# A change to a kernel

A Trainium2 kernel in raw Bass. Each change is traced through the code before it is run; then its result is given, and at the end why.

## The inputs

From the reference program:

~~~python
kernel_name = 'mk_conv_seq_d4_conv_nchw64_r4_4caf64'
~~~

The reference program's inputs, by name, type and shape:

~~~text
x: float32 [8, 16, 64, 64]
L0_conv_gn_w: float32 [16]
L0_conv_gn_b: float32 [16]
L0_conv_gate_w: float32 [16, 16]
L0_conv_gate_b: float32 [16]
L0_conv_upd_w: float32 [16, 16]
L0_conv_upd_b: float32 [16]
L1_conv_w1: float32 [96, 16]
L1_conv_g1: float32 [96]
L1_conv_b1: float32 [96]
L1_conv_m1: float32 [96]
L1_conv_v1: float32 [96]
L1_conv_wd: float32 [96, 1, 3, 3]
L1_conv_g2: float32 [96]
L1_conv_b2: float32 [96]
L1_conv_m2: float32 [96]
L1_conv_v2: float32 [96]
L1_conv_we: float32 [8, 16, 96]
L1_conv_g3: float32 [16]
L1_conv_b3: float32 [16]
L1_conv_m3: float32 [16]
L1_conv_v3: float32 [16]
L1_conv_wr: float32 [8, 16]
L1_conv_br: float32 [8]
L2_conv_w1: float32 [16, 16, 3, 3]
L2_conv_b1: float32 [16]
L2_conv_ow1: float32 [18, 16, 3, 3]
L2_conv_ob1: float32 [18]
L2_conv_g1: float32 [16]
L2_conv_be1: float32 [16]
L2_conv_w2: float32 [16, 16, 3, 3]
L2_conv_b2: float32 [16]
L2_conv_ow2: float32 [18, 16, 3, 3]
L2_conv_ob2: float32 [18]
L2_conv_g2: float32 [16]
L2_conv_be2: float32 [16]
L3_conv_centers1: float32 [16, 144]
L3_conv_gamma1: float32 [16]
L3_conv_beta1: float32 [16]
L3_conv_centers2: float32 [16, 144]
L3_conv_gamma2: float32 [16]
L3_conv_beta2: float32 [16]
~~~

## The kernel

This version passes the check below. Parts that the changes do not touch are left out, as marked.

~~~python
from contextlib import ExitStack
import numpy as np
import concourse.bass as bass
from concourse import mybir
F32 = mybir.dt.float32
I32 = mybir.dt.int32
BF16 = mybir.dt.bfloat16
ALU = mybir.AluOpType
ACT = mybir.ActivationFunctionType
AX = mybir.AxisListType
P = 128
B, C, H, W = 8, 16, 64, 64
N = H * W
CH = 512
NCH = N // CH
PIECE = N // 4
CR = CH // W
HID, NT = 96, B * 96 // P
Q = 32
NG3 = HID // Q
NGRP = B * NG3
E = 8
K = 9
PW = W + 2
PADN = PW * PW
XW = W + 4
XN = XW * XW
BLK = 16
BR = H // BLK
BPX = BR * W
QW = 16
NBK = 6
X0 = [0, 11, 22, 33, 44, 54]
WB = [11, 11, 10]
NU = len(WB)
HALO = 3
XQ = W + 2 * HALO
SLOTS = 4
NB = H // SLOTS
KR = K * SLOTS
ER = KR + 3
TW = 22
SX = W // 2
NM = NB // 2
GR = 2 * SLOTS
MROWS = GR + 2
KP = 16
ZROWS = 12
NCHUNK = NB // 2
CHUNKS = [(8 * c + 1 if c else 0, min(8 * c + 9, H)) for c in range(NCHUNK)]
CHUNK_ROWS = 9
XLIM, YLIM, XMID = 1.5, 1.0, 0.5
EPS = 1e-5
D2_EPS = 1e-12
REACH = 67
SPAN = REACH + 1
NG = 5
VEC = {}
# ... lines 59 to 65 left out
NVEC = sum(w for _, w in VEC.values())
WREP = {}
# ... lines 68 to 71 left out
NWREP = sum(w for _, w in WREP.values())
TENSOR_HALVES = ((0, 0), (1, 0), (1, 1), (2, 0), (3, 0), (4, 0), (4, 1), (5, 0), (5, 1))
VECTOR_HALVES = ((0, 1), (2, 1), (3, 1))
BLOCKS = (((1, 0), (1, 1)), ((2, 0), (2, 1)), ((3, 0), (3, 1)), ((4, 0), (4, 1)), ((5, 0), (5, 1)), (), (), (), ())
ROUTE_STEP, MIX_STEP = 7, 8
FIRST_TAP, SECOND_TAP = 3, 6
CONST = {}
# ... lines 79 to 81 left out
    CONST[name] = (sum(w for _, w in CONST.values()), width)
NCONST = sum(w for _, w in CONST.values())
# ... lines 84 to 86 left out
    def put(name, value):
        o, w = CONST[name]
        c[:, o:o + w] = value
# ... lines 90 to 112 left out
def build(nc, x, const, entries, vectors, weights, offset_weights, hidden_weights, out):
    with ExitStack() as ctx:
        SIZE = 53200
        arena = ctx.enter_context(nc.sbuf_tensor("arena", [P, SIZE], F32))
        taken = [0]
        def place(width, at=None):
            if at is None:
                at = taken[0]
                taken[0] += width
            assert at + width <= SIZE, (at, width)
            return at
        def ap(at, dims, p0=0, pn=P):
            return bass.AP(arena, at + p0 * SIZE, [[SIZE, pn]] + [list(d) for d in dims])
        def cols(at, n, p0=0, pn=P):
            return ap(at, [[1, n]], p0, pn)
        CON = place(NCONST)
        VE = place(NVEC)
        WR = place(NWREP)
        def con(name, i=0, n=None):
            o, w = CONST[name]
            return cols(CON + o + i, w if n is None else n)
        def vec(name, i=0, n=1, pn=P):
            o, _ = VEC[name]
            return cols(VE + o + i, n, 0, pn)
        SMALL = place(720)
        small_at = [SMALL]
        def small(n):
            small_at[0] += n
            assert small_at[0] <= SMALL + 720
            return small_at[0] - n
        MATS = place(2 * P + NT * P + NGRP * Q + NT * K * Q)
        W_GATE, W_UPD, W_HID = MATS, MATS + P, MATS + 2 * P
        W_OUT = W_HID + NT * P
        W_WIDE = place(4 * Q)
        W_DIAG = W_OUT + NGRP * Q
        W_MIX = MATS + 2 * K * Q
        W_GATE_X, W_UPD_X = W_DIAG, W_DIAG + P
        W_CONV = [MATS, W_DIAG]
        W_S64 = [W_OUT, W_DIAG + 2 * K * Q]
        assert 2 * K * Q <= (2 + NT) * P and K * 64 <= NGRP * Q and 2 * K * Q + K * 64 <= NT * K * Q
        BIG = taken[0]
        T_HID = [place(N) for _ in range(NT)]
        T_PAD = [place(PADN) for _ in range(4)]
        XIN = place(N)
        INS = ER * W
        GS = ER * TW
        RING = 3
        IN = BIG
        INK = 2 * KR * W
        IN_AT = (IN, IN + 2 * INS, IN + 2 * INS + INK)
        assert (NB - 1) % 3 == 0
        G = IN_AT[2] + INK
        YA = G + RING * 3 * GS
        XA = YA + N
        assert T_PAD[0] <= XA and XA + XN <= T_PAD[3]
        SAMP = XA + XN
        SPAR = 2 * GR * K * SX
        SR = GR * K * SX
        SE = SAMP + 2 * SPAR
        ZB = SE + 2 * 3 * SX
        ZROW = NBK * 64
        ZC = ZB + ZROWS * ZROW
        ZCB = CHUNK_ROWS * C
        ZCS = NBK * ZCB
        place(0, ZC + 2 * ZCS)
        XT = SAMP
        RAW = YA
        D1 = SAMP + SPAR
        NATS = 4 * CH
        assert 8 * CH <= SPAR and 2 * NATS <= min(N, SPAR)
        PROJ = T_PAD[3] + PADN - 2 * CH
        xt_d = nc.dram_tensor("columns", [2, XQ, 4, H, C], F32, kind="Internal").ap()
        off_d = nc.dram_tensor("offsets", [2, B * KP, H, W], F32, kind="Internal").ap()
        batch_d = nc.dram_tensor("offsets_by_batch", [B, NB, 2 * INS], F32, kind="Internal").ap()
        flag_d = nc.dram_tensor("reach", [P, 8], F32, kind="Internal").ap()
        psum = ctx.enter_context(nc.psum_tensor("psum", [P, 8, CH], F32))
        def ps(bank, off, n, pn=P):
            return psum[0:pn, bank, off:off + n]
        def ps_q(quadrant, bank):
            return psum[quadrant * Q:(quadrant + 1) * Q, bank, 0:CH]
        def ps_t(half, bank, off, n):
            return psum[half * 64:(half + 1) * 64, bank, off:off + n]
        def ap_ps(bank, dims, off=0):
            return bass.AP(psum, bank * CH + off, [[8 * CH, P]] + [list(d) for d in dims])
        def sem(name):
            return ctx.enter_context(nc.semaphore(name))
# ... lines 199 to 230 left out
        s_tp = sem("columns_turned")
        s_xta, s_xtv = sem("columns_copied_by_scalar"), sem("columns_copied_by_vector")
        s_xs = [sem("first_columns_stored"), sem("other_columns_stored")]
        s_zc = [sem("even_windows_loaded"), sem("odd_windows_loaded")]
        s_zv, s_za = sem("window_rows_spread_by_vector"), sem("window_rows_spread_by_scalar")
        s_cv, s_cve = sem("offset_products_ready"), sem("offsets_written")
        s_d1 = sem("offsets_bounded")
        s_ds = [sem(f"bounded_offsets_stored_{m}") for m in range(4)]
        s_in = [[sem(f"{axis}_offsets_loaded_{i}_of_three") for axis in "xy"] for i in range(3)]
        s_ar = [sem(f"offsets_arranged_{i}_of_four") for i in range(4)]
        s_u, s_nd, s_g = sem("offset_distances_ready"), sem("y_terms_ready"), sem("tent_products_ready")
        s_un, s_se = sem("samples_ready"), sem("samples_copied")
        s_ct, s_yc, s_yd = sem("rows_contracted"), sem("rows_copied"), sem("shared_rows_added")
        s_am, s_fd, s_fb = sem("reach_ready"), sem("reach_stored"), sem("reach_loaded")
        s_red = sem("chunk_reach_ready")
        s_rw, s_ro, s_rs, s_rp = (sem("far_weights_ready"), sem("far_offsets_spread"), sem("far_samples_ready"),
                                  sem("far_products_ready"))
        s_any, s_fc = sem("farthest_known"), sem("far_chain")
        s_nrm = sem("normed_relu_ready")
        s_dw3, s_cz = sem("distance_weights_ready"), sem("second_padding_cleared")
        s_sq, s_box = sem("squares_ready"), sem("box_sums_ready")
        s_dp, s_d2, s_dist = sem("distance_products_ready"), sem("squared_distances_ready"), sem("distances_ready")
        s_hp, s_ha, s_hv = sem("border_rows_moved"), sem("borders_by_scalar"), sem("borders_by_vector")
        s_x3, s_x3v = sem("second_input_by_scalar"), sem("second_input_by_vector")
        s_fin, s_res = sem("final_sums_ready"), sem("results_ready")
        block = ctx.enter_context(nc.Block())
        def conv_bank(m):
            return 4 if m % 2 == 0 else 0
        HALF = N // 2
        HALF_ROWS = H // 2 + 2
        def dw_bank(step):
            return 0 if (len(TENSOR_HALVES) - 1 - step) % 2 == 0 else 4
        def blocks_before(step):
            return 2 + sum(len(blocks) for blocks in BLOCKS[:step])
        XR = T_HID[4]
        WIDE = [(t, pair, half) for t, half in VECTOR_HALVES for pair in range(4)
                if any(n // (2 * NG3) == pair for n in range(4 * t, 4 * t + 4))]
        assert len(WIDE) <= 4
        def spread_pair(pair, half):
            return XR + (2 * pair + half) * CH
        STAT, MV, GV, NC_ = small(6 * NCH), small(4), small(4), small(4)
        ROUT = small(max(B, C))
        XSP = small(NCH)
        W_XS = small(B)
        BN = small(3 * NT)
        B2Q = small(2 * NG3)
        GB, GBN, UB = small(1), small(1), small(1)
        NBV = 2 * NT + 1 + NG3
        BV = small(NBV)
        BT2 = small(NT)
        S3, B3 = small(1), small(1)
        WDS = small(NT * K)
        XS = small(1)
        FM = small(4 * 4 * 8)
        FMAX = small(8)
        OB = small(2)
        OBQ = small(4)
        COUNT = small(1)
        ENTRY = small(6)
        LAST = small(1)
        C2 = small(2)
        T0, T1, T2, T3, T4, T5 = T_HID
        FSEL, FW = IN_AT[2], IN_AT[2] + P
        FO = FW + P
        FN = FO + 2 * BPX
        FTY, FTX, FROW, FACC = (FN + (2 + i) * BPX for i in range(4))
        FSUM = G
        FCONV = FSUM + 2 * K
        assert FACC + BPX <= G and FCONV + 2 * K * P <= YA
        FALL = IN_AT[1]
        FKEY = FALL + P * 8
        FHIT = FKEY + K * BLK
        FATTR = FHIT + K * BLK
        FREACH = FATTR + 6 * K * BLK
        FNUMBER = FREACH + 2 * K * BLK
        FTAP = FNUMBER + K * BLK
        assert FNUMBER + 5 * K * BLK <= IN_AT[2]
        REGION = 2 * CR
        RP = REGION + 2
        PAIRN = RP * PW
# ... lines 311 to 316 left out
        W_DT = [place(K * P, MATS), place(K * P, SAMP)]
        JUNK = [MATS + K * P, SAMP + K * P]
        assert (K + 2) * P <= (2 + NT) * P + NGRP * Q
        SPLIT = PW // 2 + 1
        def xa_rows(ch):
            return ap(XA + (ch * CR + 2) * XW + 2, [[XW, CR], [1, W]])
        def pad_rows(buf, row, col):
            return ap(buf + row * PW + col, [[PW, CR], [1, W]])
        def loaded(eng, at, low, high):
            return eng.value_load(cols(at, 1, 0, 1).bitcast(I32), min_val=low, max_val=high)
        def in_rows(n):
            return ER if n in (0, NB - 1) else KR
        def in_at(n, axis):
            return IN_AT[n % 3] + axis * in_rows(n) * W
        def in_count(L, n):
            return 64 * ((NB + 2 - n % 3) // 3 * L + n // 3 + 1)
        def arranged(L, n):
            return 32 * ((14 if n % 4 in (0, 3) else 12) * L + 3 * (n // 4 + 1) + (2 if n % 4 == 0 or n == NB - 1 else 0))
        def g_at(unit, d):
            return G + (unit % RING * 3 + d) * GS
        def z_at(row, blk):
            return ZB + (row - 1) % ZROWS * ZROW + blk * 64
        def fresh_rows(n):
            return (0 if n == 0 else SLOTS * n + 1), min(SLOTS * n + SLOTS + 1, H)
        def window_rows(n):
            first, end = fresh_rows(n)
            c = next(c for c, (a, b) in enumerate(CHUNKS) if a <= first < b)
            return c, ((0, 1), (1, end)) if n == 0 else ((first, end),)
        def spread_views(c, a, b, i):
            return (ap(z_at(a, 0) + i * C, [[64, NBK], [ZROW, b - a], [1, C]]),
                    ap(ZC + c % 2 * ZCS + (a - CHUNKS[c][0]) * C, [[ZCB, NBK], [C, b - a], [1, C]]))
        def spread_part(eng, c, a, b, i):
            return eng.tensor_scalar(*spread_views(c, a, b, i), con("image4", i, 1), None, ALU.mult)
        def turned_rows(g_, r, step):
            return (ap(XT + (4 * g_ + r) * C, [[step * C, 2], [H // 2 * C, B], [1, C]]),
                    ap_ps(g_, [[step * P, 2], [C, B], [1, C]], r * P))
        def row_parts(bank, s, rho, y, rows):
            return ((ap(YA + y * W + WB[0] * s, [[W, rows], [TW, 2], [1, WB[0]]]),
                     ap_ps(bank, [[SX, rows], [WB[0], 2], [1, WB[0]]], rho * SX)),
                    (ap(YA + y * W + 2 * TW + WB[2] * s, [[W, rows], [1, WB[2]]]),
                     ap_ps(bank, [[SX, rows], [1, WB[2]]], rho * SX + 2 * WB[0])))
        UNITS = NB * NU
        @block.sync
        def _(sp):
            for i in range(4):
                sp.dma_start(cols(XIN + i * PIECE, PIECE),
                             x.rearrange("b c h w -> (b c) (h w)")[:, i * PIECE:(i + 1) * PIECE]
                             ).then_inc(s_x[i], 16)
            sp.dma_start(cols(CON, NCONST), const).then_inc(s_const, 16)
            sp.dma_start(cols(VE, NVEC), vectors).then_inc(s_vec, 16)
            sp.dma_start(cols(WR, NWREP), weights).then_inc(s_wrep, 16)
            sp.dma_start(cols(W_HID, NT * P), hidden_weights).then_inc(s_hw, 16)
            sp.wait_ge(s_padz, 1)
            for first in (0, W + HALO):
                for r in range(2):
                    sp.dma_start(bass.AP(xt_d.tensor, (r * XQ + first) * 4 * H * C, [[H * C, 4 * HALO], [1, H * C]]),
                                 cols(T_PAD[3], H * C, 0, 4 * HALO)).then_inc(s_zp, 16)
            for pair in (0, 2):
                for ch in range(NCH):
                    sp.wait_ge(s_xsum, ch + 1)
                    sp.dma_start(cols(spread_pair(pair, ch // 4), CH, Q * (ch % 4), Q),
                                 cols(XIN + ch * CH, CH, Q * pair, Q)
                                 ).then_inc(s_xr0[ch // 4] if pair == 0 else s_xr2, 16)
            def store_offsets(L, m):
                sp.wait_ge(s_d1, 4 * L + m + 1)
                for axis in range(2):
                    for h in range(2):
                        sp.dma_start(bass.AP(off_d.tensor, axis * B * KP * N + (2 * m + h) * CH,
                                             [[N, 2 * KP], [2 * KP * N, 4], [1, CH]]),
                                     ap(D1 + m % 2 * NATS, [[CH, 4], [1, CH]], 64 * axis + Q * h, Q)
                                     ).then_inc(s_ds[m], 16)
            def arrange_batch(L, n):
# ... lines 389 to 391 left out
                elif L == 1:
                    sp.wait_ge(s_u, NB)
                def taps(ky, at, step, row, rows):
                    for axis in range(2):
                        sp.dma_start(bass.AP(batch_d.tensor, (2 * n * ER + axis * in_rows(n)) * W + at,
                                             [[2 * NB * INS, B], [step, 3], [1, rows * W]]),
                                     bass.AP(off_d.tensor, (axis * B * KP + 3 * (ky + 1)) * N + row * W,
                                             [[KP * N, B], [N, 3], [1, rows * W]])).then_inc(s_ar[n % 4], 16)
                for ky in (-1, 0, 1):
                    row = SLOTS * n - ky
# ... lines 402 to 445 left out
        def _(dve):
            v = nc.vector
            count = [0]
            def link(ins):
                count[0] += 1
                ins.then_inc(s_v, 1)
                dve.wait_ge(s_v, count[0])
            def chunk_stats(src, ch):
                return v.bn_stats(cols(STAT + 6 * ch, 6), cols(src + ch * CH, CH))
            def channel_stats(shift=None):
                link(v.bn_aggr(cols(MV, 2), cols(STAT, 6 * NCH)))
                if shift is not None:
                    link(v.tensor_tensor(cols(MV, 1), cols(MV, 1), shift, ALU.add))
                v.scalar_tensor_tensor(cols(MV + 1, 1), cols(MV, 1), cols(MV, 1), cols(MV + 1, 1), ALU.mult,
                                       ALU.add).then_inc(s_stat, 1)
# ... lines 461 to 494 left out
            def by_image(at, name, width):
                o, _ = CONST["same_image"]
                return v.tensor_tensor(ap(at, [[width, B], [1, width]]),
                                       ap(WR + WREP[name][0], [[0, B], [1, width]]),
                                       ap(CON + o, [[C, B], [0, width]]), ALU.mult)
# ... lines 500 to 547 left out
            def clip_hidden(t, half):
                first, end = (0, HALF_ROWS) if half == 0 else (HALF_ROWS, PW)
                dve.wait_ge(s_relu, NCH * t + (5 if half == 0 else NCH))
                part = cols(T_PAD[t % 4] + first * PW, (end - first) * PW)
                v.tensor_scalar(part, part, 6.0, None, ALU.min).then_inc(s_clip, 1)
            def clip_depthwise(step):
                t, half = TENSOR_HALVES[step]
                dve.wait_ge(s_dwa, 4 * step + 4)
                part = cols(T_HID[t] + half * HALF, HALF)
                v.tensor_scalar(part, part, 6.0, None, ALU.min).then_inc(s_hid, 1)
# ... lines 558 to 570 left out
            def pool_channels():
                dve.wait_ge(s_xsum, NCH)
                link(v.tensor_reduce(cols(XS, 1), cols(XSP, NCH), AX.X, ALU.add))
                v.tensor_scalar(cols(W_XS, B), ap(CON + CONST["same_image"][0], [[C, B]]), cols(XS, 1), None,
                                ALU.mult).then_inc(s_pool_w, 1)
            def spread_routing():
                dve.wait_ge(s_rsig, 1)
                v.tensor_tensor(ap(W_MIX, [[C, B], [1, C]]), ap(CON + CONST["same_channel"][0], [[0, B], [1, C]]),
                                ap(ROUT, [[1, B], [0, C]]), ALU.mult).then_inc(s_mixw, 1)
# ... lines 580 to 623 left out
            def copy_columns(L, g_):
                dve.wait_ge(s_tp, 8 * L + g_ + 1)
                v.tensor_copy(*turned_rows(g_, 0, 3))
                v.tensor_scalar(*turned_rows(g_, 1, 1), -1.0, None, ALU.mult).then_inc(s_xtv, 1)
            def bound_offsets(L, m):
                dve.wait_ge(s_cve, 16 * L + 4 * m + 4)
                if m >= 2:
                    dve.wait_ge(s_ds[m - 2], 64 * (L + 1))
                raw, d1 = RAW + m % 2 * NATS, D1 + m % 2 * NATS
                link(v.tensor_scalar(cols(d1, NATS), cols(raw, NATS), con("minus_limit"), con("limit"), ALU.max,
                                     ALU.min))
                v.tensor_tensor(ap(d1, [[W, 4 * 8], [1, W]], 0, 64), ap(d1, [[W, 4 * 8], [1, W]], 0, 64),
                                ap(CON + CONST["ramp"][0], [[0, 4 * 8], [1, W]], 0, 64), ALU.add).then_inc(s_d1, 1)
            def reach(L, m):
                ins = v.tensor_reduce(cols(FM + m * 32, 32), ap(RAW + m % 2 * NATS, [[W, 32], [1, W]]), AX.X, ALU.max,
                                      apply_absolute_value=True)
                ins.then_inc(s_red, 1)
                if m == 3:
                    dve.wait_ge(s_red, 4 * (L + 1))
                    v.tensor_reduce(cols(FMAX, 8), ap(FM, [[1, 8], [8, 16]]), AX.X, ALU.max).then_inc(s_am, 1)
            def batch(L, n):
# ... lines 645 to 648 left out
                for u in range(NU):
                    unit = NU * n + u
                    part = lambda at: ap(at + u * TW, [[W, rows], [1, 2 * WB[u]]])
                    term = lambda d: ap(g_at(unit, d), [[TW, rows], [1, 2 * WB[u]]])
                    dve.wait_ge(s_nd, UNITS * L + unit + 1)
                    for odd in range(2):
                        own = ap(g_at(unit, 1) + odd * TW, [[2 * TW, KR // 2], [1, 2 * WB[u]]])
                        v.scalar_tensor_tensor(own, own, 1.0, ap(tx + odd * W + u * TW, [[2 * W, KR // 2], [1, 2 * WB[u]]]),
                                               ALU.subtract, ALU.mult, reverse0=(odd == 1))
                    v.scalar_tensor_tensor(term(0), part(ty), 0.0, part(tx), ALU.max, ALU.mult)
                    v.scalar_tensor_tensor(term(2), part(ty), 0.0, part(tx), ALU.min, ALU.mult).then_inc(s_g, 1)
            def spread_windows(L, n):
                c, parts = window_rows(n)
                dve.wait_ge(s_zc[c % 2], 64 * (NCHUNK // 2 * L + c // 2 + 1))
                dve.wait_ge(s_un, UNITS * L + NU * max(n - 1, 0))
                for a, b in parts:
                    for i in range(2):
                        ins = spread_part(v, c, a, b, i)
                ins.then_inc(s_zv, 1)
            def add_shared_rows(L, j):
                dve.wait_ge(s_yc, NM * L + j + 1)
                for s in range(2):
                    for own, new in row_parts(4 + 2 * (j % 2) + s, s, 0, GR * j - 1, 2):
                        ins = v.tensor_tensor(own, own, new, ALU.add)
                ins.then_inc(s_yd, 1)
            def far_link(ins, last=False):
                ins.then_inc(s_fc, 1)
                if last:
                    dve.wait_ge(s_fc, dve.snap(far_chain) + 1)
                dve.reg_add(far_chain, far_chain, 1)
                if not last:
                    dve.wait_ge(s_fc, dve.snap(far_chain))
            far_chain = dve.alloc_register("far_chain")
            far_done = dve.alloc_register("far_done_by_vector")
            dve.reg_mov(far_chain, 0)
            dve.reg_mov(far_done, 0)
            def far_block(L):
                every = lambda at, n: ap(at, [[K * BLK, n], [1, K * BLK]], 0, 1)
                far_link(v.tensor_reduce(cols(LAST, 1, 0, 1), every(FKEY, 1), AX.X, ALU.max))
                far_link(v.tensor_scalar(every(FHIT, 1), every(FKEY, 1), cols(LAST, 1, 0, 1), None, ALU.is_equal))
# ... lines 689 to 711 left out
                v.tensor_tensor(ap(FW, [[C, B], [1, C]]),
                                ap(WR + WREP[f"cw{L}"][0] + kx * C + ky * (3 * C), [[0, B], [1, C]]),
                                ap(CON + CONST["same_image"][0], [[C, B], [0, C]]), ALU.mult).then_inc(s_rw, 1)
                dve.reg_add(far_done, far_done, 1)
                dve.wait_ge(s_ro, dve.snap(far_done))
# ... lines 717 to 721 left out
                for off, at, plane, size in ((FO, step_at(blk + ky + (SPAN - 1)), rows, H),
# ... lines 723 to 727 left out
                    far_link(v.tensor_scalar(cols(off, BPX), cols(off, BPX), at, None, ALU.subtract))
                def tent_before_relu(dst, off, i):
                    far_link(v.tensor_scalar(cols(dst, BPX), cols(off, BPX), -1.0, step_at(i + 1), ALU.mult, ALU.add))
                    far_link(v.scalar_tensor_tensor(cols(dst, BPX), cols(off, BPX), step_at(i - 1), cols(dst, BPX),
                                                    ALU.subtract, ALU.min))
# ... lines 733 to 758 left out
            def far_taps(L):
                dve.wait_ge(s_fb, 32 * (L + 1))
                flat = lambda at: cols(at, K * BLK, 0, 1)
                both = cols(FREACH, 2 * K * BLK, 0, 1)
                for i, axis in enumerate((1, 0)):
                    for h in range(2):
                        ins = v.tensor_reduce(ap(FREACH + i * K * BLK + h * 8, [[BLK, K], [1, 8]], 0, 1),
                                              ap(FALL + (axis * 4 + h * 2) * 128, [[8, K], [1, 8], [128, 2]], 0, 1),
                                              AX.X, ALU.max)
                link(ins)
                link(v.tensor_scalar(flat(FREACH + K * BLK), flat(FREACH + K * BLK), XMID, None, ALU.subtract))
                link(v.tensor_scalar(cols(FATTR, 2 * K * BLK, 0, 1), both, REACH - 2.0, None, ALU.min))
                link(v.scalar_tensor_tensor(both, both, 1.0, cols(FATTR, 2 * K * BLK, 0, 1), ALU.is_gt, ALU.mult))
                link(v.tensor_scalar(both, both, 1.0, None, ALU.add))
                link(v.tensor_tensor(flat(FHIT), flat(FREACH), flat(FREACH + K * BLK), ALU.max))
                link(v.tensor_scalar(flat(FHIT), flat(FHIT), 1.0, None, ALU.is_gt))
                link(v.tensor_reduce(cols(LAST, 1, 0, 1), flat(FHIT), AX.X, ALU.add))
                v.tensor_scalar(flat(FREACH + K * BLK), flat(FREACH + K * BLK), 1.0, None, ALU.add)
                v.tensor_tensor(flat(FKEY), flat(FHIT), flat(FNUMBER), ALU.mult)
                v.tensor_copy(cols(COUNT, 1, 0, 1).bitcast(I32), cols(LAST, 1, 0, 1)).then_inc(s_any, 1)
                dve.wait_ge(s_any, L + 1)
                return loaded(dve, COUNT, 0, K * BLK)
            def far_samples(L, many):
                with dve.If(many > 0):
                    with dve.Fori(0, many):
                        far_block(L)
            def distance_weights(L):
                o = WR + WREP[f"dt{L}"][0]
                link(v.tensor_scalar(cols(o, K * C), cols(o, K * C), -2.0, None, ALU.mult))
                v.tensor_tensor(ap(W_DT[L], [[P, K], [C, B], [1, C]]), ap(o, [[C, K], [0, B], [1, C]]),
                                ap(CON + CONST["same_image"][0], [[0, K], [C, B], [0, C]]),
                                ALU.mult).then_inc(s_dw3, 1)
                link(v.tensor_tensor_reduce(cols(JUNK[L], K * C), cols(WR + WREP[f"cn{L}"][0], K * C),
                                            cols(WR + WREP[f"cn{L}"][0], K * C), 1.0, 0.0, ALU.mult, ALU.add,
                                            cols(C2 + L, 1)))
            def layer2(L):
# ... lines 795 to 798 left out
                    copy_columns(L, g_)
                reach(L, 0)
                for m in (1, 2):
                    bound_offsets(L, m)
                    reach(L, m)
                for n in range(NB):
                    if n < 2:
                        spread_windows(L, n)
                    batch(L, n)
                    if n == 0:
                        bound_offsets(L, 3)
                        reach(L, 3)
                    j = n // 2 - 2
                    if n % 2 == 0 and j >= 1:
                        add_shared_rows(L, j)
                many = far_taps(L)
                dve.wait_ge(s_yd, (NM - 1) * L + NM - 3)
                for ch in range(NM - 3):
                    chunk_stats(YA, ch)
                for j in (NM - 2, NM - 1):
                    add_shared_rows(L, j)
                    dve.wait_ge(s_yd, (NM - 1) * L + j)
                    chunk_stats(YA, j - 1)
                dve.wait_ge(s_yc, NM * (L + 1))
                link(chunk_stats(YA, NM - 1))
                far_samples(L, many)
                channel_stats(vec(f"db{L}"))
                norm_coefficients(1 + L, C, vec(f"dg{L}"), vec(f"dbe{L}"), vec(f"db{L}"))
                for ch in range(NCH):
                    dve.wait_ge(s_nrm, NCH * L + ch + 1)
                    v.tensor_tensor(xa_rows(ch), xa_rows(ch), ap(YA + ch * CH, [[W, CR], [1, W]]),
                                    ALU.add).then_inc(s_xa, 1)
            for L in range(2):
                layer2(L)
            def box(L, rows, pitch, src, dst):
                sq = lambda dx: ap(src + dx, [[pitch, rows], [1, W]])
                hs = ap(dst, [[W, rows], [1, W]])
                link(v.tensor_tensor(hs, sq(0), sq(1), ALU.add))
                return v.tensor_tensor(hs, hs, sq(2), ALU.add)
            def boxes_of_images():
                for part, (first, end) in enumerate(((0, SPLIT), (SPLIT, PW))):
                    dve.wait_ge(s_sq, part + 1)
                    box(0, end - first, XW, SQ3 + (first + 1) * XW + 1, HS3 + first * W).then_inc(s_box, 1)
            def boxes_of_pairs():
                for i in range(4):
                    dve.wait_ge(s_sq, 2 + i + 1)
                    box(1, REGION, PW, SQ3 + i * PAIRN + PW, HS3 + (i * RP + 1) * W).then_inc(s_box, 1)
                dve.wait_ge(s_sq, 7)
                sq = lambda dx: ap(SQ3 + dx, [[PAIRN, 4], [(RP - 1) * PW, 2], [1, W]])
                hs = ap(HS3, [[RP * W, 4], [(RP - 1) * W, 2], [1, W]])
                link(v.tensor_tensor(hs, sq(0), sq(1), ALU.add))
                v.tensor_tensor(hs, hs, sq(2), ALU.add).then_inc(s_box, 1)
# ... lines 851 to 866 left out
            def second_input():
                dve.wait_ge(s_cz, 1)
                dve.wait_ge(s_coef, 4)
                part = lambda i: ap(XP3 + i * PAIRN + PW + 1, [[PW, REGION], [1, W]])
                for i in (2, 3):
                    ins = v.tensor_scalar(part(i), ap(D3 + 2 * i * CH, [[W, REGION], [1, W]]), cols(NC_, 1),
                                          cols(NC_ + 1, 1), ALU.mult, ALU.add)
                link(ins)
                for i in (2, 3):
                    v.tensor_scalar(part(i), part(i), 0.0, None, ALU.max).then_inc(s_x3v, 1)
            def copy_lower_borders():
                dve.wait_ge(s_hp, 2)
                for j in range(3):
                    ins = v.tensor_copy(ap(XP3 + (RP - 1) * PW + 1, [[PAIRN, 4], [1, W]], Q * j, Q),
                                        psum[Q * j:Q * (j + 1), 4 + j + 1, 4 * W:8 * W].rearrange(
                                            "p (i w) -> p i w", w=W))
                ins.then_inc(s_hv, 1)
# ... lines 884 to 894 left out
        def _(act):
            a = nc.scalar
            def deviation(n):
                act.wait_ge(s_var, n + 1)
                a.activation(cols(GV + 3, 1), cols(GV + 2, 1), ACT.Sqrt).then_inc(s_std, 1)
# ... lines 900 to 924 left out
            act.wait_ge(s_padz, 1)
            def hidden(t, half, bank):
                if t == 3:
                    act.wait_ge(s_zp, 64)
                if t >= 4:
                    act.wait_ge(s_dw, 4 + 4 * max(step for step, part in enumerate(TENSOR_HALVES) if part[0] == t - 4))
                    act.wait_ge(s_dvd, sum(part[0] <= t - 4 for part in VECTOR_HALVES))
                for i in range(4):
                    ch = 4 * half + i
                    act.wait_ge(s_c1, NCH * t + ch + 1)
                    a.activation(pad_rows(T_PAD[t % 4], ch * CR + 1, 1), ap_ps(bank + i, [[W, CR], [1, W]]),
                                 ACT.Relu, bias=cols(BN + NT + t, 1), scale=cols(BN + t, 1)).then_inc(s_relu, 1)
            def depthwise_relu(step):
                t, half = TENSOR_HALVES[step]
                for i in range(4):
                    act.wait_ge(s_dw, 4 * step + i + 1)
                    a.activation(cols(T_HID[t] + half * HALF + i * CH, CH), ps(dw_bank(step) + i, 0, CH), ACT.Relu,
                                 bias=cols(B2Q + (4 * t + i) % NG3, 1)).then_inc(s_dwa, 1)
# ... lines 943 to 966 left out
            def copy_columns(L, g_):
                act.wait_ge(s_tp, 8 * L + g_ + 1)
                a.activation(*turned_rows(g_, 0, 3), ACT.Copy)
                a.activation(*turned_rows(g_, 1, 1), ACT.Copy, scale=-1.0).then_inc(s_xta, 1)
            def copy_offsets(L, m):
                if m >= 2:
                    act.wait_ge(s_red, 4 * L + m - 1)
                    act.wait_ge(s_d1, 4 * L + m - 1)
                for i in range(4):
                    act.wait_ge(s_cv, 16 * L + 4 * m + i + 1)
                    a.activation(cols(RAW + m % 2 * NATS + i * CH, CH), ps(conv_bank(m) + i, 0, CH), ACT.Identity,
                                 bias=cols(OB + L, 1)).then_inc(s_cve, 1)
            def spread_windows(L, n):
                c, parts = window_rows(n)
                act.wait_ge(s_zc[c % 2], 64 * (NCHUNK // 2 * L + c // 2 + 1))
                act.wait_ge(s_un, UNITS * L + NU * max(n - 1, 0))
                for a, b in parts:
                    for i in range(2 if n < 2 else 0, 4):
                        ins = nc.scalar.activation(*spread_views(c, a, b, i), ACT.Copy, scale=con("image4", i, 1))
                ins.then_inc(s_za, 1)
            def distances(L, n):
                act.wait_ge(s_in[n % 3][0], in_count(L, n))
                tx = cols(in_at(n, 0), in_rows(n) * W)
                a.activation(tx, tx, ACT.Abs, bias=con("minus_q")).then_inc(s_u, 1)
            def y_terms(L, unit):
                n, u = divmod(unit, NU)
                if u == 0:
                    act.wait_ge(s_in[n % 3][1], in_count(L, n))
                if unit >= RING:
                    act.wait_ge(s_un, UNITS * L + unit - RING + 1)
                a.activation(ap(g_at(unit, 1), [[TW, KR], [1, 2 * WB[u]]]),
                             ap(in_at(n, 1) + u * TW, [[W, KR], [1, 2 * WB[u]]]), ACT.Abs).then_inc(s_nd, 1)
            def copy_samples(L, unit):
                n, u = divmod(unit, NU)
                w, bank = WB[u], unit % 2 * 2
                act.wait_ge(s_un, UNITS * L + unit + 1)
                if n // 2 >= 2:
                    act.wait_ge(s_ct, NM * L + n // 2 - 1)
                edge = n in (0, NB - 1)
                to = SAMP + n // 2 % 2 * SPAR + n % 2 * SLOTS * K * SX + u * WB[0]
                for half, sign in ((0, 1.0), (1, -1.0)):
                    ins = a.activation(ap(to + half * 2 * K * SX, [[SR, 2], [SX, 2 * K], [1, w]]),
                                       ap_ps(bank, [[CH, 2], [w, 2 * K], [1, w]], half * 2 * K * w), ACT.Copy, scale=sign)
                if edge:
                    ins = a.activation(ap(SE + u * WB[0], [[3 * SX, 2], [SX, 3], [1, w]]),
                                       ap_ps(bank, [[CH, 2], [w, 3], [1, w]], KR * w), ACT.Copy,
                                       scale=-1.0 if n == 0 else 1.0)
                ins.then_inc(s_se, 1)
            def copy_rows(L, j):
                rho = 1 if j == 0 else 2
                y = GR * j - 1 + rho
                act.wait_ge(s_ct, NM * L + j + 1)
                for s in range(2):
                    for own, new in row_parts(4 + 2 * (j % 2) + s, s, rho, y, min(GR * j + GR + 1, H) - y):
                        ins = a.activation(own, new, ACT.Copy)
                ins.then_inc(s_yc, 1)
            act.wait_ge(s_ob, 1)
            for L in range(2):
                act.wait_ge(s_xa, NCH * (L + 1))
                copy_offsets(L, 0)
                for g_ in (0, 2, 4, 6):
                    copy_columns(L, g_)
# ... lines 1029 to 1059 left out
            for L in range(2):
                if L == 0:
                    for first, end in ((0, SPLIT + 1), (SPLIT + 1, XW)):
                        act.wait_ge(s_xa, 2 * NCH + (5 if first == 0 else NCH))
                        a.activation(cols(SQ3 + first * XW, (end - first) * XW), cols(XA + first * XW, (end - first) * XW),
                                     ACT.Square).then_inc(s_sq, 1)
# ... lines 1066 to 1102 left out
        def _(pe):
            t_ = nc.tensor
            def group_sums(n, mask):
                pe.wait_ge(s_stat, n + 1)
                t_.matmul(ps(0, 0, 2), con(mask), cols(MV, 2), start=True, stop=True).then_inc(s_grp, 1)
            pe.wait_ge(s_const, 16)
            group_sums(0, "same_pair")
            pe.wait_ge(s_w0, 2)
            pe.wait_ge(s_coef, 1)
            t_.matmul(ps(7, 0, 1), cols(W_GATE, P), cols(NC_ + 1, 1), start=True, stop=True)
            t_.matmul(ps(7, 1, 1), cols(W_UPD, P), cols(NC_ + 1, 1), start=True, stop=True).then_inc(s_lb, 1)
            pe.wait_ge(s_w0, 4)
            for ch in range(NCH):
                if ch >= 4:
                    pe.wait_ge(s_g_act, ch - 3)
                t_.matmul(ps(ch % 4, 0, CH), cols(W_GATE_X, P), cols(XIN + ch * CH, CH), start=True,
                          stop=True).then_inc(s_gate, 1)
                if ch == 3:
                    pe.wait_ge(s_gb, 1)
                if ch >= 4:
                    pe.wait_ge(s_blend, ch - 3)
                t_.matmul(ps(4 + ch % 4, 0, CH), cols(W_UPD_X, P), cols(XIN + ch * CH, CH), start=True,
                          stop=True).then_inc(s_upd, 1)
            pe.wait_ge(s_blend, NCH)
            pe.wait_ge(s_hw, 16)
            pe.wait_ge(s_g_act, NCH)
            def first_hidden():
                for ch in range(NCH):
                    pe.wait_ge(s_xsum, ch + 1)
                    t_.matmul(ps(dw_bank(ch // 4) + ch % 4, 0, CH), cols(W_HID, P), cols(XIN + ch * CH, CH), start=True,
                              stop=True).then_inc(s_c1, 1)
            def hidden(t, half, bank):
                pe.wait_ge(s_relu, 4 * (2 * t + half))
                if t < 3:
# ... lines 1137 to 1141 left out
                for i in range(4):
# ... lines 1143 to 1146 left out
                    ins.then_inc(s_c1, 1)
            def route(bank):
                pe.wait_ge(s_pool_w, 1)
                t_.matmul(ps(bank, 0, B), cols(WR + WREP["wr"][0], P), cols(W_XS, B), start=True,
                          stop=True).then_inc(s_route, 1)
            def mix_experts(bank):
                pe.wait_ge(s_mixw, 1)
                for g_ in range(NG3):
                    ins = t_.matmul(ps(bank, g_ * P, P), cols(WR + WREP["we"][0] + g_ * P, P), cols(W_MIX, P),
                                    start=True, stop=True)
                ins.then_inc(s_mix, 1)
# ... lines 1158 to 1219 left out
            for L in range(2):
# ... lines 1221 to 1233 left out
                def turn_columns(g_):
                    for r in range(4 * g_, 4 * g_ + 4):
                        for half in range(2):
                            ins = t_.matmul(ps_t(half, g_, r % 4 * P, P), cols(XA + (half * H // 2 + r + 2) * XW + 2, W),
                                            con("ident"), start=True, stop=True)
                    ins.then_inc(s_tp, 1)
                def sample(unit):
# ... lines 1241 to 1249 left out
                    for p in rows_:
# ... lines 1251 to 1253 left out
                        for s in range(2):
                            for r in range(2):
                                window = cols(z_at(p, 2 * u + s), 64, 64 * r, 64)
                                ins = t_.matmul(ps_t(s, bank + r, first * K * w, many * K * w), window,
                                                ap(g_at(unit, d0) + first * TW + s * w,
                                                   [[GS + TW, many], [SLOTS * TW, K], [1, w]], 64 * r, 64),
                                                start=(p == rows_[0]), stop=(p == rows_[-1]), skip_group_check=True)
                                if (n, p) in ((0, 0), (NB - 1, H - 1)):
                                    ins = t_.matmul(ps_t(s, bank + r, KR * w, 3 * w), window,
                                                    ap(g_at(unit, 0 if n == 0 else 2) + KR * TW + s * w,
                                                       [[TW, 3], [1, w]], 64 * r, 64),
                                                    start=False, stop=(p == rows_[-1]), skip_group_check=True)
                    ins.then_inc(s_un, 1)
                def contract(j, first=0, end=K):
                    if first == 0:
                        pe.wait_ge(s_se, UNITS * L + 2 * NU * (j + 1))
                        if j >= 2:
                            pe.wait_ge(s_yc, NM * L + j - 1)
                        if j >= 3:
                            pe.wait_ge(s_yd, (NM - 1) * L + j - 2)
                    for k in range(first, end):
                        for r in range(2):
                            for s in range(2):
                                bank = 4 + 2 * (j % 2) + s
                                weights_ = cols(W_S64[L] + k * 64, 64, 64 * s, 64)
                                ins = t_.matmul(ps_t(r, bank, (2 - k // 3) * SX, GR * SX), weights_,
                                                ap(SAMP + j % 2 * SPAR + r * SR + k * SX, [[K * SX, GR], [1, SX]],
                                                   64 * s, 64),
                                                start=(k == 0), stop=(k == K - 1), skip_group_check=True)
                                if (j, k // 3) in ((0, 0), (NM - 1, 2)):
                                    ins = t_.matmul(ps_t(r, bank, (1 if j == 0 else GR) * SX, SX), weights_,
                                                    cols(SE + (r * 3 + k % 3) * SX, SX, 64 * s, 64),
                                                    start=False, stop=(k == K - 1), skip_group_check=True)
                    if end == K:
                        ins.then_inc(s_ct, 1)
                pe.wait_ge(s_wc, 16 * (L + 1))
                convolve(0)
# ... lines 1291 to 1312 left out
                def far_block():
# ... lines 1314 to 1326 left out
                    pe.wait_ge(s_rs, pe.snap(far_done))
                    t_.matmul(ps(1, 0, BPX), cols(FW, P), cols(FACC, BPX), start=True, stop=True).then_inc(s_rp, 1)
                pe.wait_ge(s_any, L + 1)
                many = loaded(pe, COUNT, 0, K * BLK)
# ... lines 1331 to 1334 left out
            def move_borders():
                pe.wait_ge(s_x3, 2)
                pe.wait_ge(s_x3v, 2)
                for row, step, at in ((REGION, 1, 0), (1, -1, 4 * W)):
                    for j in range(4):
                        if 0 <= j + step < 4:
                            ins = t_.matmul(psum[Q * (j + step):Q * (j + step + 1), 4 + j, at:at + 4 * W],
                                            cols(CON + CONST["ident"][0] + Q * j, Q, Q * j, Q),
                                            ap(XP3 + row * PW + 1, [[PAIRN, 4], [1, W]], Q * j, Q),
                                            start=True, stop=True)
                    ins.then_inc(s_hp, 1)
            def distances(L):
                def image(row, i, j):
                    if L == 0:
                        return ap(XA + (REGION * j + row + 1) * XW + 1, [[XW, CR], [1, W]], Q * i, Q)
                    return ap(XP3 + j * PAIRN + row * PW, [[PW, CR], [1, W]], Q * i, Q)
                def sums(row, i, j):
                    return cols(HS3 + ((REGION * j if L == 0 else RP * j) + row) * W, CH, Q * i, Q)
                def taps(c, first, end):
                    for step in range(first, end):
                        k = (step + 3) % K
                        if L == 1 and step == 6 and c == 0:
                            pe.wait_ge(s_ha, 1)
                            pe.wait_ge(s_hv, 1)
                        for i in range(4):
                            for j in range(4):
                                at = image(CR * c + k // 3, i, j)
                                at = bass.AP(at.tensor, at.offset + k % 3, at.ap)
                                t_.matmul(ps_q(j, 4 * c + i), cols(W_DT[L] + k * P + Q * i, Q, Q * i, Q), at,
                                          start=(step == 0), stop=False)
                def norms(c):
                    if c == 0:
                        pe.wait_ge(s_box, 2 if L == 0 else 7)
                    for ky in range(3):
                        for i in range(4):
                            for j in range(4):
                                ins = t_.matmul(ps_q(j, 4 * c + i),
                                                cols(CON + CONST["same_image"][0] + Q * i, Q, Q * i, Q),
                                                sums(CR * c + ky, i, j), start=False, stop=(ky == 2))
                            if ky == 2:
                                ins.then_inc(s_dp, 1)
# ... lines 1376 to 1392 left out
        def _(pool):
# ... lines 1394 to 1404 left out
            def fill_wide_weights():
                pool.wait_ge(s_wo, 1)
                pool.wait_ge(s_woz, 1)
                for part, n in [(part, n) for part, (t, pair, _) in enumerate(WIDE) for n in range(4 * t, 4 * t + 4)
                                if n // (2 * NG3) == pair]:
                    ins = g.tensor_copy(cols(W_WIDE + part * Q, Q, Q * (n % 4), Q), cols(W_OUT + n * Q, Q, Q * (n % 4), Q))
                ins.then_inc(s_wide, 1)
            def store_columns(L, part):
                first, end = ((0, 20), (20, 32))[part]
                groups = (3, 2) if part == 0 else (4, 4)
                pool.wait_ge(s_xta, 4 * L + groups[0])
                pool.wait_ge(s_xtv, 4 * L + groups[1])
                for half in range(2):
                    for r in range(2):
                        g.dma_start(bass.AP(xt_d.tensor, ((r * XQ + HALO) * 4 * H + half * H // 2 + first) * C,
                                             [[4 * H * C, W], [H * C, 4], [1, (end - first) * C]]),
                                     ap(XT + r * 4 * H // 2 * C + first * C, [[H // 2 * C, 4], [1, (end - first) * C]],
                                        64 * half, 64)).then_inc(s_xs[part], 16)
# ... lines 1423 to 1435 left out
            def load_batch(L, n):
                pool.wait_ge(s_ar[n % 4], arranged(L, n))
                if n >= 3:
                    pool.wait_ge(s_g, UNITS * L + NU * (n - 2))
                for axis in range(2):
                    for half in range(2):
                        for r in range(2):
                            g.dma_start(cols(in_at(n, axis), in_rows(n) * W, 64 * r + 32 * half, 32),
                                        bass.AP(batch_d.tensor, 2 * (4 * r * NB + n) * INS + axis * in_rows(n) * W,
                                                [[0, QW // 2], [2 * NB * INS, 4], [1, in_rows(n) * W]])
                                        ).then_inc(s_in[n % 3][axis], 16)
            for pair in (1, 3):
                for ch in range(NCH):
                    pool.wait_ge(s_xsum, ch + 1)
                    g.dma_start(cols(spread_pair(pair, ch // 4), CH, Q * (ch % 4), Q),
                                cols(XIN + ch * CH, CH, Q * pair, Q)
                                ).then_inc(s_xr1[ch // 4] if pair == 1 else s_xr3, 16)
            fill_wide_weights()
            pool.wait_ge(s_zp, 64)
# ... lines 1455 to 1469 left out
def layout(i):
# ... lines 1471 to 1474 left out
    def vec(name, value):
        o, w = VEC[name]
        vectors[:, o:o + w] = value.reshape(P, w)
    def wrep(name, value):
        o, w = WREP[name]
        weights[:, o:o + w] = value.reshape(P, w)
    per_channel = lambda a: np.tile(f(a), B)
# ... lines 1482 to 1488 left out
    by_tile = lambda a: np.tile(f(a), (B,) + (1,) * (f(a).ndim - 1)).reshape(NT, P, -1).transpose(1, 0, 2)
# ... lines 1490 to 1492 left out
    for name in ("g2", "b2", "m2", "v2"):
        vec(name + "q", np.tile(f(i["L1_conv_" + name]).reshape(NG3, Q).T, (P // Q, 1)))
# ... lines 1495 to 1500 left out
    per_image = lambda a: np.tile(f(a), (B, 1))
# ... lines 1502 to 1504 left out
    wrep("we", np.tile(f(i["L1_conv_we"]).reshape(E * C, NG3, 1, Q), (1, 1, P // Q, 1)))
# ... lines 1506 to 1521 left out
    for t in range(NT):
        for j in range(4):
            image, group = divmod(4 * t + j, NG3)
            rows = np.arange(P) // C == image if t == 0 else np.arange(P) // C % 2 == image % 2
            hidden_weights[rows, t, j] = np.tile(w1[Q * group:Q * (group + 1)].T, (rows.sum() // C, 1))
    return vectors, weights, offset_weights, hidden_weights.reshape(P, NT * P)
def kernel(**inputs):
# ... lines 1529 to 1535 left out
    args = [nc.dram_tensor(k, a.shape, F32, kind="ExternalInput").ap() for k, a in arrays.items()]
    args.append(nc.dram_tensor("out_0", (B, C, H, W), F32, kind="ExternalOutput").ap())
# ... lines 1538 to 1541 left out
~~~

## The check

Each version is built for the chip and then run in the instruction-level simulator with its race detector on. The run must end, and the outputs must be finite and agree with the reference within bounds. A version can fail by a data race, a semaphore race, a deadlock, NaN or inf, wrong values, a read of memory that it has not written, or a refusal by the build. The simulator fills memory that was never written with NaN and refuses most reads of bytes that still belong to an earlier tile.

## Change 1, to the kernel above

~~~diff
--- before.py
+++ after.py
@@ -240,7 +240,7 @@
         s_ar = [sem(f"offsets_arranged_{i}_of_four") for i in range(4)]
         s_u, s_nd, s_g = sem("offset_distances_ready"), sem("y_terms_ready"), sem("tent_products_ready")
         s_un, s_se = sem("samples_ready"), sem("samples_copied")
-        s_ct, s_yc, s_yd = sem("rows_contracted"), sem("rows_copied"), sem("shared_rows_added")
+        s_ct, s_yc = sem("rows_contracted"), sem("rows_copied")
         s_am, s_fd, s_fb = sem("reach_ready"), sem("reach_stored"), sem("reach_loaded")
         s_red = sem("chunk_reach_ready")
         s_rw, s_ro, s_rs, s_rp = (sem("far_weights_ready"), sem("far_offsets_spread"), sem("far_samples_ready"),
@@ -350,11 +350,12 @@
         def turned_rows(g_, r, step):
             return (ap(XT + (4 * g_ + r) * C, [[step * C, 2], [H // 2 * C, B], [1, C]]),
                     ap_ps(g_, [[step * P, 2], [C, B], [1, C]], r * P))
-        def row_parts(bank, s, rho, y, rows):
-            return ((ap(YA + y * W + WB[0] * s, [[W, rows], [TW, 2], [1, WB[0]]]),
-                     ap_ps(bank, [[SX, rows], [WB[0], 2], [1, WB[0]]], rho * SX)),
-                    (ap(YA + y * W + 2 * TW + WB[2] * s, [[W, rows], [1, WB[2]]]),
-                     ap_ps(bank, [[SX, rows], [1, WB[2]]], rho * SX + 2 * WB[0])))
+        def row_parts(bank, s, rho, y, rows, p0=0, pn=P):
+            of_bank = lambda dims, off: bass.AP(psum, p0 * 8 * CH + bank * CH + off, [[8 * CH, pn]] + dims)
+            return ((ap(YA + y * W + WB[0] * s, [[W, rows], [TW, 2], [1, WB[0]]], p0, pn),
+                     of_bank([[SX, rows], [WB[0], 2], [1, WB[0]]], rho * SX)),
+                    (ap(YA + y * W + 2 * TW + WB[2] * s, [[W, rows], [1, WB[2]]], p0, pn),
+                     of_bank([[SX, rows], [1, WB[2]]], rho * SX + 2 * WB[0])))
         UNITS = NB * NU
         @block.sync
         def _(sp):
@@ -665,12 +666,6 @@
                     for i in range(2):
                         ins = spread_part(v, c, a, b, i)
                 ins.then_inc(s_zv, 1)
-            def add_shared_rows(L, j):
-                dve.wait_ge(s_yc, NM * L + j + 1)
-                for s in range(2):
-                    for own, new in row_parts(4 + 2 * (j % 2) + s, s, 0, GR * j - 1, 2):
-                        ins = v.tensor_tensor(own, own, new, ALU.add)
-                ins.then_inc(s_yd, 1)
             def far_link(ins, last=False):
                 ins.then_inc(s_fc, 1)
                 if last:
@@ -808,18 +803,12 @@
                     if n == 0:
                         bound_offsets(L, 3)
                         reach(L, 3)
-                    j = n // 2 - 2
-                    if n % 2 == 0 and j >= 1:
-                        add_shared_rows(L, j)
                 many = far_taps(L)
-                dve.wait_ge(s_yd, (NM - 1) * L + NM - 3)
-                for ch in range(NM - 3):
+                dve.wait_ge(s_yc, NM * L + NM - 1)
+                for ch in range(NM - 2):
                     chunk_stats(YA, ch)
-                for j in (NM - 2, NM - 1):
-                    add_shared_rows(L, j)
-                    dve.wait_ge(s_yd, (NM - 1) * L + j)
-                    chunk_stats(YA, j - 1)
                 dve.wait_ge(s_yc, NM * (L + 1))
+                chunk_stats(YA, NM - 2)
                 link(chunk_stats(YA, NM - 1))
                 far_samples(L, many)
                 channel_stats(vec(f"db{L}"))
@@ -1013,7 +1002,7 @@
                                        scale=-1.0 if n == 0 else 1.0)
                 ins.then_inc(s_se, 1)
             def copy_rows(L, j):
-                rho = 1 if j == 0 else 2
+                rho = 1 if j == 0 else 0
                 y = GR * j - 1 + rho
                 act.wait_ge(s_ct, NM * L + j + 1)
                 for s in range(2):
@@ -1269,9 +1258,14 @@
                         pe.wait_ge(s_se, UNITS * L + 2 * NU * (j + 1))
                         if j >= 2:
                             pe.wait_ge(s_yc, NM * L + j - 1)
-                        if j >= 3:
-                            pe.wait_ge(s_yd, (NM - 1) * L + j - 2)
                     for k in range(first, end):
+                        if k == K - 1 and j >= 1:
+                            pe.wait_ge(s_yc, NM * L + j)
+                            for r in range(2):
+                                for s in range(2):
+                                    for old, new in row_parts(4 + 2 * (j % 2) + s, s, 0, GR * j - 1, 2, 64 * r, 64):
+                                        t_.matmul(new, cols(CON + CONST["ident"][0] + 64 * r, 64, 64 * r, 64), old,
+                                                  start=False, stop=False, skip_group_check=True)
                         for r in range(2):
                             for s in range(2):
                                 bank = 4 + 2 * (j % 2) + s
~~~

### Trace

1. The diff, hunk by hunk.
- Hunk 1: drops the semaphore `s_yd`.
- Hunk 2: `row_parts` gains `p0, pn`; both the `YA` view and the PSUM view can cover a partition range.
- Hunk 3: removes DVE `add_shared_rows`, with its wait on `s_yc` and its increment of `s_yd`.
- Hunk 4: DVE `layer2` waits on `s_yc` in place of `s_yd` before `chunk_stats(YA, ch)`.
- Hunk 5: ACT `copy_rows` uses `rho = 0` for j ≥ 1, so it copies 10 rows from bank `4 + 2*(j%2) + s`.
- Hunk 6: PE `contract` drops the `s_yd` wait. At k = 8 and j ≥ 1 it waits on `s_yc` and adds identity matmuls from `YA` into banks 4 to 7.

2. Constants. NB = 16, NM = 8, GR = 8, SX = 32, TW = 22, WB = [11, 11, 10], K = 9, NU = 3, UNITS = 48. PSUM has a partition pitch of 8·512 elements, so `p0 * 8 * CH` is the right offset. With p0 = 0 and pn = 128, `of_bank` equals the old `ap_ps` view.

3. Rows. Tap k writes bank columns `(2 - k // 3) * SX` onward for 256 columns, so bank rows 0 to 9 fill columns 0 to 319. Bank row rho is image row 8j − 1 + rho.
- j = 0: rho 1, y = 0, rows = 9, image rows 0 to 8.
- j = 1: y = 7, rows = 17 − 7 = 10, image rows 7 to 16.
- j = 4: image rows 31 to 40.
- j = 7: y = 55, rows = 64 − 55 = 9, bank columns 0 to 287.
The new matmuls read `YA` rows 8j − 1 and 8j, which `copy_rows(j−1)` wrote as its last two rows, s = 0 and 1 together covering all 64 columns. That function ends with `ins.then_inc(s_yc, 1)`, so after copy j − 1 the count is 8L + j, which matches `pe.wait_ge(s_yc, NM * L + j)`. The read has a writer and a wait.

4. Does ACT overwrite rows 8j − 1 and 8j while PE reads them? `copy_rows(j)` waits for `s_ct >= NM * L + j + 1`, raised by the last matmul of contract j, issued after the identity matmuls. The Trainium skill, TensorE: Matmul & The Clock Gate, states that matmuls start and end in program order. The overwrite follows the read.

5. Accumulation bits. Only k = 0 has `start=True`, which clears bits for the bank on quadrants 64r to 64r + 63. k = 0 to 2 write columns 64 to 319, k = 3 to 5 columns 32 to 287, k = 6 and 7 columns 0 to 255. At k = 8 the bits of columns 0 to 63 are set, so the identity matmul adds, and tap 8 adds afterwards. The output covers columns 0 to 21 and 22 to 31 of bank rows 0 and 1, each once. `ident[64r:64r+64, 64r:64r+64]` is a 64×64 identity, and output, weights and moving operand all start at partition 64r. The sum equals the old DVE add, up to fp32 rounding.

6. Operand shapes. The moving operand has free dims [2, 2, 11] with steps 64, 22, 1, or [2, 10]; the output has [2, 2, 11] with steps 32, 11, 1. Counts agree (44 and 20), all fp32, SBUF in and PSUM out, inside one bank. The Trainium skill does not say whether a multi-dimensional matmul output is refused; this stays a small build risk.

7. Which PE row tile writes which bank? The tap matmul is `ps_t(r, bank, ...)` with `bank = 4 + 2 * (j % 2) + s`, and `weights_` and the `SAMP` operand start at partition `64 * s`. So bank 4 + s is written only by row tile s, on both output halves r. The new matmul takes `cols(... + 64 * r, 64, 64 * r, 64)` and `old` at partition `64 * r`, so its row tile is r, and it writes bank s on partitions 64r onward.

8. Running j = 1, banks 6 and 7, as (row tile, bank, output partitions):
- k = 7 taps: (0, 6, 0–63), (1, 7, 0–63), (0, 6, 64–127), (1, 7, 64–127).
- identity r = 0: (0, 6, 0–63) twice, then (0, 7, 0–63) twice.
- identity r = 1: (1, 6, 64–127) twice, then (1, 7, 64–127) twice.
- k = 8 taps: (0, 6, 0–63), (1, 7, 0–63), (0, 6, 64–127), (1, 7, 64–127).
Bank 7, partitions 0–63, is written by row tile 1 (k = 7), then row tile 0 (identity), then row tile 1 (k = 8). Bank 6, partitions 64–127, is written by row tiles 0, 1, 0. Both sequences hit the same columns 0 to 63.

9. Does any wait separate these? The only one in `contract` is `pe.wait_ge(s_yc, NM * L + j)` between k = 7 and the identity group. It waits on ACT's copy of j − 1, which depends on contract j − 1, not on taps of contract j. No semaphore is raised by the k = 7 taps or by the identity matmuls, and k = 8 follows with no wait. The Trainium skill, PSUM — Partial Sum Buffer, states that different row tiles may not access one bank at the same time, that software must synchronise them, and that such writes to one bank × quadrant raise a collision error. Matmuls on different row tiles overlap in time even though they finish in order. The conflict stands from L = 0, j = 1, and repeats for each j up to 7.

10. Removed waits. `pe.wait_ge(s_yd, ...)` guarded bank reuse against the DVE read; DVE no longer reads these banks here. ACT's read of contract j − 2 is still covered by `s_yc >= NM * L + j - 1`. Later users of banks 4 to 7 are in parts left out (`convolve`, `distance`). Any remaining `s_yd` use there cannot be seen; every printed use is removed.

11. DVE statistics. `s_yc >= 8L + 7` means copies 0 to 6 are done, so rows 0 to 54 are final. Chunks 0 to 5 are rows 0 to 47. Copy 7 writes rows 55 to 63, disjoint from them. Chunks 6 and 7 (rows 48 to 63) follow `s_yc >= NM * (L + 1)`. All eight chunks are taken once, in distinct `STAT` slots, with `link` on the last.

12. Deadlock? PE now stalls in contract j until copy j − 1. That copy needs `s_ct` of contract j − 1, already issued, plus whatever precedes it in ACT's stream. The ACT and PE loop orders (lines 1029 to 1059, 1291 to 1312) are left out, so a cycle through `s_un` cannot be tested on printed lines.

13. Weighing. Semaphore counts, row indices and accumulation bits close. The fault that remains is that of steps 8 and 9: unordered writes from two row tiles into one bank × quadrant, present in the instruction stream on every schedule, first at contract j = 1 of L = 0. A deadlock or a refusal of the output pattern is only possible. The forecast is a PSUM bank conflict reported as a race.

Verdict before the run: it fails with a data race (chance of passing: 27 in 100).

### Result

The version failed with a data race.

~~~text
PsumBankConflict: PSUM bank conflict (core 0): PE WRITE(psum) and the earlier PE WRITE(psum) both use PSUM bank 7, partitions 0-31, and nothing orders them: the earlier instruction is PE instruction #2745 and engine PE is only synchronized with PE instructions through #2707. PSUM collision: two Tensor Engine matmuls from different row tiles (stationary operands at SBUF partitions 64 and 0, tiling mode 64x64) write the same PSUM bank quadrant (partitions 0-63 and 0-63) without ordering. The PE array runs different row tiles of one tiling mode concurrently; on trn2 this is NRT error 1004 (PSUM_COLLISION) at 4 or more fp32 columns per matmul and silently wrong sums at 1-2 columns.
Prior Instruction I-7054 :  PE Matmult out=[dt.float32@psum_set+3584:[[4096, 64], [1, 256]]] in=[dt.float32@arena_set+3447030:[[53200, 64], [288, 8], [1, 32]], dt.float32@arena_set+3409372:[[53200, 64], [1, 64]]] start_tensor_calc=False stop_tensor_calc=False tile_size=(64, 64) tile_position=(64, 0) 
Current Instruction I-7086 :  PE Matmult out=[dt.float32@psum_set+3584:[[4096, 64], [32, 2], [1, 22]]] in=[dt.float32@arena_set+29137:[[53200, 64], [64, 2], [22, 2], [1, 11]], dt.float32@arena_set:[[53200, 64], [1, 64]]] start_tensor_calc=False stop_tensor_calc=False tile_size=(64, 64) tile_position=(0, 0) 
~~~

## Trying a fix

Steps 7 to 9 found this. I-7054, tile position (64, 0), is the k = 7 tap into bank 7; I-7086, position (0, 0), is the r = 0, s = 1 identity matmul into partitions 0-63. One full-array identity per part supplies every half without a competing row tile.

~~~diff
--- before.py
+++ after.py
@@ -1262,9 +1262,8 @@
                         if k == K - 1 and j >= 1:
                             pe.wait_ge(s_yc, NM * L + j)
-                            for r in range(2):
-                                for s in range(2):
-                                    for old, new in row_parts(4 + 2 * (j % 2) + s, s, 0, GR * j - 1, 2, 64 * r, 64):
-                                        t_.matmul(new, cols(CON + CONST["ident"][0] + 64 * r, 64, 64 * r, 64), old,
-                                                  start=False, stop=False, skip_group_check=True)
+                            for s in range(2):
+                                for old, new in row_parts(4 + 2 * (j % 2) + s, s, 0, GR * j - 1, 2):
+                                    t_.matmul(new, con("ident"), old, start=False, stop=False,
+                                              skip_group_check=True)
                         for r in range(2):
                             for s in range(2):
~~~

The identity matmul now takes all 128 rows and columns, so it is no second row tile of the 64x64 mode; the taps keep row tile s for bank s. The set bits still make it add, and the outputs, counts and waits stay as they were. The risks are that full-array and 64x64 writes are also held unordered, or that the left-out loop order hides a deadlock. Both look smaller than the case for a pass. Chance of passing: 80 in 100.

The patched version passed the check.

The run confirms that the full-array identity clears the reported pair and that no other fault appears in the simulator, values included; the patched version was not run on a chip. The patch cures the fault and keeps the add on PE. No printed caller now uses `p0` and `pn` of `row_parts`. The fear of a hidden deadlock rested on left-out lines and did not come true.

## Why change 1 failed

The Trainium skill, PSUM — Partial Sum Buffer, gives the rule: matmuls from different row tiles of one tiling mode must not write one bank × quadrant unsynchronised. Before the change `contract` wrote each of these banks from one row tile, since taps into bank `4 + 2 * (j % 2) + s` take their operands from partition `64 * s`. At 44 columns (2 × 22) a chip would raise error 1004 if the two writes overlapped in time.

The trace in hindsight. Steps 7 to 9 decided it, and they hold. Step 10 is wrong to place the later users of banks 4 to 7 in left-out parts alone: `turn_columns`, `move_borders` and PE's `distances` are printed and write those banks. The 10 rows of step 1's hunk 5 are 9 at j = 7, as step 3 has it. Neither bears on the verdict.

Step 9's single wait and step 8's adjacency rested on the left-out calls of `contract`; the message confirms that no wait covers the tap. The mirror case on bank 6, partitions 64–127, was not reported, and the patched version lacks it.

Step 6's doubt is settled: the build accepted the strided output. Steps 10 and 12 rested on left-out lines; the patched version keeps the same `s_yc` waits and ends in the simulator with correct values.

To carry over. When a matmul on a partition slice is added to a PSUM bank that tiled matmuls already write, compare its operands' start partition (the row tile) with that of every other writer of the same bank × quadrant that no wait separates from it. Program order on PE does not separate different row tiles of one tiling mode.
